# A change to a kernel

A Trainium2 kernel in raw Bass for eight cores. Each change is traced through the code before it is run; then its result is given, and at the end why.

## The inputs

From the reference program:

~~~python
kernel_name = 'mk_prb_d1_jaxref_1024_5ec320'
~~~

The reference program's inputs, by name, type and shape, before any split over the cores:

~~~text
L0_attn_x: float32 [4, 4096, 1024]
L0_attn_Wq: float32 [1024, 1024]
L0_attn_Wk: float32 [1024, 1024]
L0_attn_Wv: float32 [1024, 2048]
L0_attn_Wg: float32 [1024, 2048]
L0_attn_Wgk1: float32 [1024, 16]
L0_attn_Wgk2: float32 [16, 1024]
L0_attn_bgk2: float32 [1024]
L0_attn_Wo: float32 [2048, 1024]
L0_attn_rms_w: float32 [512]
L0_ffn_gate_W: float32 [1024, 4]
L0_ffn_gate_b: float32 [4]
L0_ffn_W1: float32 [4, 1024, 1024]
L0_ffn_b1: float32 [4, 1024]
L0_ffn_g1: float32 [4, 1024]
L0_ffn_be1: float32 [4, 1024]
L0_ffn_W2: float32 [4, 1024, 1024]
L0_ffn_b2: float32 [4, 1024]
L0_ffn_g2: float32 [4, 1024]
L0_ffn_be2: float32 [4, 1024]
~~~

## The kernel

This version passes the check below. Parts that the changes do not touch are left out, as marked.

~~~python
import numpy as np
import concourse.bass as bass
import concourse.mybir as mybir
from concourse.bass_utils import run_bass_kernel_spmd
F32 = mybir.dt.float32
BF16 = mybir.dt.bfloat16
ALU = mybir.AluOpType
ACT = mybir.ActivationFunctionType
AXL = mybir.AxisListType
D = 1024
DK = 1024
DV = 2048
H = 4
HDK = DK // H
HDV = DV // H
NE = 4
LR = 16
NDC = D // 128
NKC = DK // 128
NVC = DV // 128
CH = 128
GN = 16.0
LN16 = float(np.log(1.0 / GN))
EPS = 1e-5
class Cfg:
    def __init__(self, ST=1024, NST=2, NPST=2, debug=False, stop_after=None):
        self.ST = ST
        self.NST = NST
        self.NPST = NPST
        self.T = ST * NST
        self.P = ST * NPST
        self.NTC = ST // 128
        self.NBLK = ST // 512
        self.debug = debug
        self.stop_after = stop_after
class Sem:
    def __init__(self, h, name):
        self.h = h
        self.n = 0
        self.name = name
class Prog:
    ENGINES = ("sync", "scalar", "vector", "tensor", "gpsimd")
    def __init__(self):
        self.q = {e: [] for e in self.ENGINES}
    def emit(self, eng, fn, wait=(), inc=None, inck=1):
        wait = tuple((s, v) for (s, v) in wait if v > 0)
        for s, v in wait:
            assert v <= s.n, f"wait on future {s.name}: {v} > {s.n}"
        if inc is not None:
            inc.n += inck
        def run(e, fn=fn, wait=wait, inc=inc, inck=inck):
            for s, v in wait:
                e.wait_ge(s.h, v)
            r = fn(e)
            if inc is not None:
                r.then_inc(inc.h, inck)
        self.q[eng].append(run)
def _rearr(ap):
    return ap.rearrange("(c p) n -> p c n", p=128)
MM_TAGS = []
MM_BIR = {}
def build(cfg: Cfg):
# ... lines 63 to 66 left out
    ST, NTC, NBLK = cfg.ST, cfg.NTC, cfg.NBLK
    NCH = ST // CH
    dt = nc.dram_tensor
    x_tm = dt("x_tm", [cfg.T, D], F32, kind="ExternalInput").ap()
    xp_tm = dt("xp_tm", [cfg.P, D], F32, kind="ExternalInput").ap()
# ... lines 72 to 78 left out
    Wk_p = dt("Wk_p", [D, DK], F32, kind="ExternalInput").ap()
    Wv_p = dt("Wv_p", [D, DV], F32, kind="ExternalInput").ap()
    Wgk1_p = dt("Wgk1_p", [128, NDC * LR], F32, kind="ExternalInput").ap()
    Wgk2_p = dt("Wgk2_p", [LR, DK], F32, kind="ExternalInput").ap()
    bgk2c_p = dt("bgk2c_p", [128, NKC], F32, kind="ExternalInput").ap()
# ... lines 84 to 104 left out
        def dout(nm, shape, dtp):
            dbg[nm] = dt("dbg_" + nm, shape, dtp, kind="ExternalOutput").ap()
# ... lines 107 to 118 left out
    TOP = 224 * 1024 - 64
    arena = nc.alloc_sbuf_tensor("arena", [128, 207 * 1024], mybir.dt.uint8)
    BASE = nc.lookup_mloc(arena).addr
    cur = [BASE]
    offs = {}
    def alloc(name, shape, dtype, at=None):
        nbytes = int(np.prod(shape[1:])) * (2 if dtype == BF16 else 4)
        if at is None:
            a = (cur[0] + 31) // 32 * 32
            cur[0] = a + nbytes
        else:
            a = at
        assert a + nbytes <= TOP, f"SBUF overflow at {name}: {a + nbytes}"
        offs[name] = a
        return nc.alloc_sbuf_tensor_at(name, list(shape), dtype, offset=a)
    s_xn = alloc("s_xn", [128, NDC, ST], BF16)
    s_qg = alloc("s_qg", [128, NKC, ST], BF16)
    s_kd = alloc("s_kd", [128, NKC, ST], BF16)
    s_kgT = alloc("s_kgT", [128, NCH, NKC, 128], BF16)
    s_S = alloc("s_S", [128, NKC, HDV], BF16)
# ... lines 139 to 141 left out
    big0 = (cur[0] + 31) // 32 * 32
# ... lines 143 to 161 left out
    v0 = (cur[0] + 31) // 32 * 32
# ... lines 163 to 169 left out
    si0 = (cur[0] + 31) // 32 * 32
# ... lines 171 to 184 left out
    s_cols = alloc("s_cols", [128, 2, 8, NTC], F32)
    s_mcol = alloc("s_mcol", [128, 2, 4, NTC], F32)
    s_gsc = alloc("s_gsc", [128, 96], F32)
# ... lines 188 to 191 left out
    s_wgk1 = alloc("s_wgk1", [128, NDC, LR], BF16)
    s_gateW = alloc("s_gateW", [128, NDC, NE], BF16)
    s_rms = alloc("s_rms", [128, 4], F32)
    s_bgk = alloc("s_bgk", [128, NKC], F32)
# ... lines 196 to 201 left out
    s_cv = alloc("s_cv", [128, 3], F32)
    assert cur[0] <= BASE + 207 * 1024, f"SBUF arena overflow: {cur[0] - BASE}"
    print("SBUF used:", cur[0] - BASE)
    pa = nc.alloc_psum_tensor("pa", [128, 512], F32)
    pb = nc.alloc_psum_tensor("pb", [128, 512], F32)
    pc_ = nc.alloc_psum_tensor("pc", [128, 512], F32)
    pd = nc.alloc_psum_tensor("pd", [128, 512], F32)
    pf1 = nc.alloc_psum_tensor("pf1", [128, 1024], F32)
    pf2 = nc.alloc_psum_tensor("pf2", [128, 1024], F32)
    sem_ctx = []
    P = Prog()
    def mksem(name):
        cm = nc.semaphore(name)
        h = cm.__enter__()
        sem_ctx.append(cm)
        return Sem(h, name)
    gd = mksem("gd")
# ... lines 219 to 229 left out
    te = mksem("te")
    ve = mksem("ve")
    sc = mksem("sc")
    def slotv(i, c, n):
        return wslot[i][:, :].rearrange("p (c n) -> p c n", n=n)[:, 0:c, :]
    def g_op(fn, wait=()):
        P.emit("gpsimd", fn, wait=wait, inc=pl)
    def g_dma(dst_ap, src_ap, wait=(), sem=None):
        P.emit("gpsimd", lambda e, d=dst_ap, s=src_ap: e.dma_start(out=d, in_=s),
               wait=wait, inc=sem or gd, inck=16)
    def x_dma(dst_ap, src_ap, wait=()):
        P.emit("scalar", lambda e, d=dst_ap, s=src_ap: e.dma_start(out=d, in_=s),
               wait=wait, inc=xd, inck=16)
    def t_dma(dst_ap, src_ap, wait=()):
        P.emit("sync",
               lambda e, d=dst_ap, s=src_ap: e.dma_start(out=d, in_=s, transpose=True),
               wait=wait, inc=tp, inck=16)
    def mm(out, lhsT, rhs, start, stop, wait=(), inc=None):
        import sys as _sys
        tag = _sys._getframe(1).f_lineno
        wdesc = ",".join(f"{s.name}>={v}" for s, v in wait)
        def _do(e, o=out, l=lhsT, r=rhs, st=start, sp=stop, tag=tag, wd=wdesc):
            ret = e.matmul(out=o, lhsT=l, rhs=r, start=st, stop=sp)
            try:
                MM_BIR[ret.ins.name] = (tag, wd)
            except Exception:
                pass
            return ret
        P.emit("tensor", _do, wait=wait, inc=inc)
    def v_op(fn, wait=(), inc=None):
        P.emit("vector", fn, wait=tuple(wait) + ((ve, ve.n),), inc=inc or ve)
    def s_op(fn, wait=(), inc=None):
        P.emit("scalar", fn, wait=tuple(wait) + ((sc, sc.n),), inc=inc or sc)
    wu_i = [0]
    wu_freed = [None, None, None, None]
    def wu_next(dram_ap2d):
        i = wu_i[0] % 4
        wu_i[0] += 1
        r, ncol = dram_ap2d.shape
        w = [wu_freed[i]] if wu_freed[i] is not None else []
        g_dma(slotv(i, r // 128, ncol), _rearr(dram_ap2d), wait=w, sem=gsl[i])
        return i
    def wu_done(i):
        wu_freed[i] = (te, te.n)
    class Rot:
        def __init__(self, banks):
            self.banks = banks
            self.mark = [None] * len(banks)
            self.i = 0
        def next(self):
            b = self.i % len(self.banks)
            self.i += 1
            m = self.mark[b]
            return self.banks[b], ([m] if m is not None else [])
        def done(self, sem):
            b = (self.i - 1) % len(self.banks)
            self.mark[b] = (sem, sem.n)
    rot = Rot([pa, pb])
    rot2 = Rot([pc_, pd, pf2[:, 512:1024]])
# ... lines 289 to 296 left out
    cm = gd.n
    v_op(lambda e: e.memset(s_S[:, :, :], 0.0), wait=[(gd, cm)])
    ones1 = c_or1[0:1, 0:128]
    def stage_A_blk(x_src, t0, blk, cpar, load_w, sq_w=()):
        par = blk % 2
        bsl = s_xt[:, par, :, :]
        xnb = s_xntm[:, par, :, :]
        rows = x_src[t0 + blk * 512: t0 + (blk + 1) * 512, :]
        g_dma(bsl[:, :, :], _rearr(rows), wait=[(gx, gx.n)] + list(load_w), sem=gx)
        gw = gx.n
        q = s_cols[:, cpar]
        for i in range(4):
            tc = blk * 4 + i
            s_op(lambda e, b=bsl, xn=xnb, i=i, tc=tc: e.activation(
                out=xn[:, i, :], in_=b[:, i, :], func=ACT.Square,
                accum_out=s_ssq[:, 2, tc:tc + 1]),
                wait=[(gx, gw), (gd, cm)] +
                     (([(tg[par], tg[par].n)] + list(sq_w)) if i == 0 else []))
            v_op(lambda e, b=bsl, q=q, i=i, tc=tc: e.reduce_sum(
                out=q[:, 0, tc:tc + 1], in_=b[:, i, :], axis=AXL.X),
                wait=[(gx, gw)])
        t = slice(blk * 4, blk * 4 + 4)
        v_op(lambda e, q=q, t=t: e.tensor_scalar(
            out=q[:, 1, t], in0=q[:, 0, t], scalar1=1.0 / D, scalar2=None,
            op0=ALU.mult), wait=[(ve, ve.n)])
        v_op(lambda e, q=q, t=t: e.tensor_tensor(
            out=q[:, 2, t], in0=q[:, 1, t], in1=q[:, 1, t], op=ALU.mult))
        v_op(lambda e, q=q, t=t: e.scalar_tensor_tensor(
            out=q[:, 3, t], in0=s_ssq[:, 2, t], scalar=1.0 / D, in1=q[:, 2, t],
            op0=ALU.mult, op1=ALU.subtract), wait=[(sc, sc.n)])
        s_op(lambda e, q=q, t=t: e.activation(out=q[:, 4, t], in_=q[:, 3, t],
             func=ACT.Ln, bias=s_cv[:, 0:1]), wait=[(ve, ve.n)])
        s_op(lambda e, q=q, t=t: e.activation(out=q[:, 5, t], in_=q[:, 4, t],
             func=ACT.Exp, scale=-0.5))
        v_op(lambda e, q=q, t=t: e.scalar_tensor_tensor(
            out=q[:, 6, t], in0=q[:, 1, t], scalar=-1.0, in1=q[:, 5, t],
            op0=ALU.mult, op1=ALU.mult), wait=[(sc, sc.n)])
        v_op(lambda e, q=q, t=t: e.tensor_scalar(
            out=q[:, 7, t], in0=q[:, 5, t], scalar1=1.0, scalar2=None,
            op0=ALU.add))
        for i in range(4):
            tc = blk * 4 + i
            v_op(lambda e, q=q, i=i, tc=tc, b=bsl, xn=xnb: e.tensor_scalar(
                out=xn[:, i, :], in0=b[:, i, :],
                scalar1=q[:, 5, tc:tc + 1], scalar2=q[:, 6, tc:tc + 1],
                op0=ALU.mult, op1=ALU.add),
                wait=[(ve, ve.n)])
        return (par, xnb, blk, (ve, ve.n))
    def stage_A_xpose(blks, xn_free):
        xnm = []
        first = [xn_free] if xn_free is not None else []
        for par, xnb, blk, am in blks:
            for i in range(4):
                tc = blk * 4 + i
                P.emit("sync",
                       lambda e, tc=tc, i=i, xn=xnb:
                       e.dma_start(out=s_xn[:, :, tc * 128:(tc + 1) * 128],
                                   in_=xn[:, i, :].rearrange("p (c n) -> p c n", n=128),
                                   transpose=True),
                       wait=[am] + first, inc=tg[par], inck=16)
                first = []
            xnm.append((tg[par], tg[par].n))
        return xnm
    def stage_A(x_src, t0, cpar):
        blks = [stage_A_blk(x_src, t0, blk, cpar, ()) for blk in range(NBLK)]
        return stage_A_xpose(blks, None)
    b_done = [None]
    g_marks = [[]]
    wu_pref = [None]
    gtm = [None]
    wfm_pending = [None]
    def load_B_smalls(smalls, gate):
        wgk1d, wgk2d, bgk2d = smalls
        pre = [(gd, gd.n), (te, te.n), (sc, sc.n)]
        g_dma(s_wgk1[:, :, :],
              wgk1d.rearrange("p (c n) -> p c n", n=LR), wait=pre)
        g_dma(s_wgk2[:, :, :], wgk2d.rearrange("k (c n) -> k c n", n=128))
        g_dma(s_bgk[:, :], bgk2d)
        if gate:
            g_dma(s_gateW[:, :, :],
                  gateW.rearrange("p (c n) -> p c n", n=NE))
        return gd.n
    def stage_B(gw, gate, xnm, epar=0, stop=None, mid=None):
        if stop == "Bs":
            return None, None
        if gate:
            for tc in range(NTC):
                for dc in range(NDC):
                    mm(pf2[:, tc * 4:(tc + 1) * 4],
                       s_xn[:, dc, tc * 128:(tc + 1) * 128], s_gateW[:, dc, :],
                       start=(dc == 0), stop=False,
                       wait=[(gd, gw), xnm[tc // 4]] if dc == 0 else [])
                mm(pf2[:, tc * 4:(tc + 1) * 4], ones1, s_gateb[:, :],
                   start=False, stop=True, inc=te if tc == NTC - 1 else None)
            gtm[0] = (te, te.n)
        for blk in range(NBLK):
            ps, w0 = rot.next()
            for dc in range(NDC):
                mm(ps[0:16, :], s_wgk1[:, dc, :],
                   s_xn[:, dc, blk * 512:(blk + 1) * 512],
                   start=(dc == 0), stop=(dc == NDC - 1),
                   wait=(w0 + [(gd, gw), xnm[blk]]) if dc == 0 else [],
                   inc=te if dc == NDC - 1 else None)
            v_op(lambda e, ps=ps, blk=blk: e.tensor_copy(
                out=s_gk1[:, blk * 512:(blk + 1) * 512], in_=ps[0:16, :]),
                wait=[(te, te.n)])
            rot.done(ve)
        if stop == "B0":
            return None, None
        for kc in range(NKC):
            for blk in range(NBLK):
                ps, w0 = rot.next()
                bsl = slice(blk * 512, (blk + 1) * 512)
                mm(ps[:, :], s_wgk2[:, kc, :], s_gk1[:, bsl], start=True,
                   stop=True,
                   wait=w0 + ([(ve, ve.n)] if kc == 0 and blk == 0 else []),
                   inc=te)
                s_op(lambda e, ps=ps, kc=kc, bsl=bsl: e.activation(
                    out=s_sg[:, kc, bsl], in_=ps[:, :], func=ACT.Sigmoid,
                    bias=s_bgk[:, kc:kc + 1]),
                    wait=[(te, te.n)] + ([(gd, gw)] if kc == 0 and blk == 0 else []))
                rot.done(sc)
        if gate:
# ... lines 420 to 423 left out
            def gsl_(i):
                return g[:, i:st4:4]
# ... lines 426 to 451 left out
            s_op(lambda e: e.activation(out=g[:, 0:st4], in_=g[:, 0:st4],
                 func=ACT.Exp), wait=[(ve, ve.n)])
            s_op(lambda e: e.activation(out=g[:, st4 + 40:st4 + 40 + NTC],
                 in_=g[:, st4 + 40:st4 + 40 + NTC], func=ACT.Exp))
# ... lines 456 to 470 left out
            for tc in range(NTC):
                v_op(lambda e, tc=tc: e.tensor_scalar(
                    out=s_wc[:, tc, :], in0=g[:, tc * 4:(tc + 1) * 4],
                    scalar1=g[:, st4 + 48 + tc:st4 + 49 + tc], scalar2=None,
                    op0=ALU.mult), wait=[(ve, ve.n)])
            wfm_pending[0] = (ve, ve.n)
        if mid is not None:
# ... lines 478 to 480 left out
        for hf in range(2):
            s_op(lambda e, hf=hf: e.activation(
                out=s_bb[:, hf * 4:(hf + 1) * 4, :], in_=s_sg[:, hf * 4:(hf + 1) * 4, :],
                func=ACT.Ln),
                wait=[(xd, xd.n), (ve, ve.n)] if hf == 0 else [])
            lnm = sc.n
            for kc in range(hf * 4, (hf + 1) * 4):
                for c in range(NCH):
                    v_op(lambda e, kc=kc, c=c: e.tensor_tensor_scan(
                        out=s_bb[:, kc, c * 128:(c + 1) * 128],
                        data0=c_os[:, :], data1=s_bb[:, kc, c * 128:(c + 1) * 128],
                        initial=0.0, op0=ALU.mult, op1=ALU.add),
                        wait=[(sc, lnm)] if (kc == hf * 4 and c == 0) else [])
            bbok_h = ve.n
            s_op(lambda e, hf=hf: e.activation(
                out=s_Em[:, hf * 4:(hf + 1) * 4, :], in_=s_bb[:, hf * 4:(hf + 1) * 4, :],
                func=ACT.Exp, scale=-1.0 / GN),
                wait=[(ve, bbok_h)] + ([(te, te.n), (tp, tp.n)] if hf == 0 else []))
            emms.append((sc, sc.n))
            s_op(lambda e, hf=hf: e.activation(
# ... lines 501 to 503 left out
        for hf in range(2):
# ... lines 505 to 509 left out
        return eqms, emms
    def proj_fm(dst, Wd, gate_sb, eq_marks, jb_ok=None):
        first = True
        firstjb = [jb_ok] if jb_ok else []
# ... lines 514 to 521 left out
        for blk in range(NBLK):
            bsl = slice(blk * 512, (blk + 1) * 512)
            for kc in range(NKC):
# ... lines 525 to 527 left out
                for dc in range(NDC):
                    mm(ps[:, :],
                       slotv(slot, NDC, 512)[:, dc, k2 * 128:(k2 + 1) * 128],
                       s_xn[:, dc, bsl], start=(dc == 0), stop=(dc == NDC - 1),
                       wait=(w0 + [(gsl[slot], gws[half])] +
                             ([(ve, ve.n)] if first else [])) if dc == 0 else [],
                       inc=te if dc == NDC - 1 else None)
# ... lines 535 to 547 left out
                v_op(lambda e, jb=jb, kc=kc, bsl=bsl: e.tensor_tensor(
                    out=dst[:, kc, bsl], in0=jb, in1=gate_sb[:, kc, bsl],
                    op=ALU.mult), wait=[(sc, sc.n)])
                jbtt[hj] = (ve, ve.n)
            bmarks.append((ve, ve.n))
        wu_done(slots[0])
        wu_done(slots[1])
        return bmarks
    def proj_tm(dst, Wd, act, vm, pre_slot=None, ev_w=(), ded=None):
        first = True
        evw = list(ev_w)
        for q4 in range(4):
# ... lines 560 to 567 left out
            for tc in range(NTC):
                ps, w0 = rot.next()
                for dc in range(NDC):
                    mm(ps[:, :], s_xn[:, dc, tc * 128:(tc + 1) * 128],
                       wview[:, dc, :],
                       start=(dc == 0), stop=(dc == NDC - 1),
                       wait=(w0 + [gwait] +
                             ([vm] if first else [])) if dc == 0 else [],
                       inc=te if dc == NDC - 1 else None)
# ... lines 577 to 582 left out
                else:
                    s_op(lambda e, ps=ps, tc=tc, q4=q4: e.activation(
                        out=dst[:, tc, q4 * 512:(q4 + 1) * 512], in_=ps[:, :],
                        func=act), wait=[(te, te.n)] + evw)
                    evw = []
                    rot.done(sc)
            if slot is not None:
                wu_done(slot)
    def stage_C(prefix, eq_marks, em_marks, pre=(None, None),
                ded=(None, None), epar=0):
        vm = (te, te.n)
        proj_tm(s_v, Wv_p if prefix else Wv, None, vm, pre_slot=pre[0],
                ded=ded[0])
        if not prefix:
            proj_tm(s_silu, Wg, ACT.Silu, vm, pre_slot=pre[1],
                    ev_w=g_marks[0], ded=ded[1])
        qbm = None
        if not prefix:
            qbm = proj_fm(s_qg, Wq, s_Eq, eq_marks, jb_ok=eq_marks[1])
        kbm = proj_fm(s_kd, Wk_p if prefix else Wk, s_Em, em_marks,
                      jb_ok=None if not prefix else eq_marks[1])
        tpms = []
        for kc in range(NKC):
            prev_tp = tp.n
            for c in range(NCH):
                v_op(lambda e, kc=kc, c=c: e.tensor_scalar(
                    out=s_kgs[:, c * 128:(c + 1) * 128],
                    in0=s_kd[:, kc, c * 128:(c + 1) * 128],
                    scalar1=s_eb[:, epar, kc, c:c + 1], scalar2=None,
                    op0=ALU.mult),
                    wait=[(ve, ve.n), (tp, prev_tp)] +
                         ([eq_marks[1], (tg[0], tg[0].n), (tg[1], tg[1].n)]
                          if (kc == 0 and c == 0) else []))
            t_dma(s_kgT[:, :, kc, :],
                  s_kgs[:, 0:NCH * 128].rearrange("p (c n) -> p c n", n=128),
                  wait=[(ve, ve.n), (te, te.n), (sc, sc.n)])
            tpms.append((tp, tp.n))
        return tpms, qbm, kbm
    def stage_DE(prefix, tpms, qbm=None, kbm=None, epar=0):
        tp0 = tp.n
        xd0 = xd.n
# ... lines 624 to 647 left out
        def diag_build(c):
            for r in range(NKC):
                w0 = [] if dg_te[r] is None else [dg_te[r]]
                if c == 0 and r == 0:
                    w0 = w0 + [(sc, ebm)]
                v_op(lambda e, r=r, c=c: e.tensor_scalar(
                    out=s_diag[:, r, :], in0=c_idb[:, :],
                    scalar1=s_eb[:, epar, r, c:c + 1],
                    scalar2=None, op0=ALU.mult), wait=w0)
            return ve.n
        dgv = diag_build(0)
        for c in range(NCH):
            if not prefix:
                for h in range(H):
                    for k in range(2):
# ... lines 663 to 670 left out
                        mm(pf2[:, h * 128:(h + 1) * 128],
                           s_kd[:, kc, c * 128:(c + 1) * 128],
                           s_qg[:, kc, c * 128:(c + 1) * 128],
                           start=(k == 0), stop=(k == 1), wait=w0,
                           inc=te if k == 1 else None)
                atm = te.n
# ... lines 677 to 684 left out
                for h in range(H):
# ... lines 686 to 689 left out
                    mm(po[:, :], s_AT[:, h, :], s_v[:, c, h * 512:(h + 1) * 512],
                       start=True, stop=False, wait=w0)
                    for k in range(2):
                        kc = 2 * h + k
# ... lines 694 to 697 left out
                    v_op(lambda e, po=po, h=h: e.tensor_copy(
                        out=s_ogc[:, h * 512:(h + 1) * 512], in_=po[:, :]),
                        wait=[(te, teo)] + ([tpms[-1]] if (c == 0 and h == 0)
                                            else []))
                    rot.done(ve)
# ... lines 703 to 708 left out
            def state_rows(c=c):
                nonlocal scpy, dgv
                for r in range(NKC):
                    pS, w2 = rot2.next()
                    mm(pS[:, :], s_diag[:, r, :], s_S[:, r, :], start=True,
                       stop=False, wait=w2 + ([(ve, dgv)] if r == 0 else []))
                    mm(pS[:, :], s_kgT[:, c, r, :],
                       s_v[:, c, (r // 2) * 512:(r // 2 + 1) * 512],
                       start=False, stop=True,
                       wait=[tpms[r]] if c == 0 else [], inc=te)
                    dg_te[r] = (te, te.n)
                    s_op(lambda e, pS=pS, r=r: e.activation(
# ... lines 721 to 728 left out
            if not prefix:
# ... lines 730 to 737 left out
                for h in range(H):
                    v_op(lambda e, h=h: e.tensor_scalar(
                        out=s_ogc[:, h * 512:(h + 1) * 512],
                        in0=s_ogc[:, h * 512:(h + 1) * 512],
                        scalar1=s_gsc[:, 84 + h:85 + h], scalar2=None,
                        op0=ALU.mult), wait=[(sc, scm)] if h == 0 else [])
                    v_op(lambda e, h=h, c=c: e.tensor_tensor(
                        out=s_ogc[:, h * 512:(h + 1) * 512],
# ... lines 746 to 760 left out
                for q in range(4):
                    for vci in range(4):
                        vc = q * 4 + vci
                        for dmh in range(2):
# ... lines 765 to 773 left out
                            mm(pf1[:, dmh * 512:(dmh + 1) * 512], s_ogf[:, vc, :],
                               slotv(slots[q], 4, 1024)[:, vci,
                                                        dmh * 512:(dmh + 1) * 512],
                               start=(vc == 0), stop=(vc == 15), wait=w0,
                               inc=te if (vc == 15 and dmh == 1) else None)
                wom = (te, te.n)
                v_op(lambda e, c=c: e.tensor_copy(out=s_attn[:, c, :],
                     in_=pf1[:, :]), wait=[wom])
                f1m = (ve, ve.n)
                state_rows()
# ... lines 784 to 786 left out
    def ln_cols(par, wcol, prev_colread):
        q = s_mcol[:, par, :, :]
        v_op(lambda e, q=q, par=par: e.tensor_tensor(
            out=q[:, 0, :], in0=s_scol[:, par, :, 0], in1=s_scol[:, par, :, 1],
            op=ALU.add), wait=[(sc, sc.n)])
        scolread = (ve, ve.n)
        v_op(lambda e, q=q: e.tensor_scalar(out=q[:, 0, :], in0=q[:, 0, :],
# ... lines 794 to 800 left out
        s_op(lambda e, q=q: e.activation(out=q[:, 2, :], in_=q[:, 1, :],
             func=ACT.Ln, bias=s_cv[:, 0:1]), wait=[(ve, ve.n)])
        s_op(lambda e, q=q: e.activation(out=q[:, 2, :], in_=q[:, 2, :],
             func=ACT.Exp, scale=-0.5))
        if wcol is not None:
            for tc in range(NTC):
                v_op(lambda e, q=q, tc=tc: e.tensor_scalar(
                    out=q[:, 2, tc:tc + 1], in0=q[:, 2, tc:tc + 1],
                    scalar1=s_wc[:, tc, wcol:wcol + 1], scalar2=None,
                    op0=ALU.mult), wait=[(sc, sc.n)])
        v_op(lambda e, q=q: e.scalar_tensor_tensor(
            out=q[:, 3, :], in0=q[:, 0, :], scalar=-1.0, in1=q[:, 2, :],
            op0=ALU.mult, op1=ALU.mult), wait=[(sc, sc.n), (ve, ve.n)])
        return scolread, ssqread, (ve, ve.n)
    def z_phase(srcv, dstv, slot_a, slot_b, brow, par, evac_gate, first_w,
# ... lines 816 to 818 left out
        for tc in range(NTC):
            for half in range(2):
# ... lines 821 to 823 left out
                for dc in range(NDC):
# ... lines 825 to 829 left out
                    mm(ps[:, :], srcv[:, dc, tc * 128:(tc + 1) * 128],
                       slotv(slot, NDC, 512)[:, dc, :],
                       start=(dc == 0), stop=False, wait=w1_)
                mm(ps[:, :], ones1, brow[0:1, half * 512:(half + 1) * 512],
                   start=False, stop=True, inc=te)
# ... lines 835 to 847 left out
            s_op(lambda e, tc=tc: e.activation(out=s_jb[:, :], in_=dstv[:, tc, :],
                 func=ACT.Square, accum_out=s_ssq[:, par, tc:tc + 1]), wait=w3)
            evms.append((sc, sc.n))
        wu_done(slot_a)
        wu_done(slot_b)
        return evms, (te, te.n)
    def apply1(e, zv, hv, par, relu_gate, p2gate, p3gate):
        marks = []
        p2m = p3m = None
        for tc in range(NTC):
# ... lines 858 to 860 left out
            v_op(lambda e_, tc=tc, zv=zv: e_.tensor_scalar(
                out=zv[:, tc, :], in0=zv[:, tc, :],
                scalar1=s_mcol[:, par, 2, tc:tc + 1],
                scalar2=s_mcol[:, par, 3, tc:tc + 1],
                op0=ALU.mult, op1=ALU.add), wait=w1_)
            w2_ = [p2gate] if (tc == 0 and p2gate is not None) else []
            v_op(lambda e_, tc=tc, zv=zv: e_.tensor_tensor(
                out=zv[:, tc, :], in0=zv[:, tc, :], in1=s_bc1[:, :],
                op=ALU.mult), wait=w2_)
            if tc == NTC - 1:
                p2m = (ve, ve.n)
            w3_ = [p3gate] if (tc == 0 and p3gate is not None) else []
            v_op(lambda e_, tc=tc, zv=zv: e_.tensor_tensor(
                out=zv[:, tc, :], in0=zv[:, tc, :], in1=s_bc2[:, :],
                op=ALU.add), wait=w3_)
            if tc == NTC - 1:
                p3m = (ve, ve.n)
# ... lines 878 to 883 left out
    def apply2_mix(e, zv, par, p2gate):
        marks = []
        p2m = None
        for tc in range(NTC):
# ... lines 888 to 890 left out
            v_op(lambda e_, tc=tc, zv=zv: e_.tensor_scalar(
                out=zv[:, tc, :], in0=zv[:, tc, :],
                scalar1=s_mcol[:, par, 2, tc:tc + 1],
                scalar2=s_mcol[:, par, 3, tc:tc + 1],
                op0=ALU.mult, op1=ALU.add), wait=w1_)
            w2_ = [p2gate] if (tc == 0 and p2gate is not None) else []
            v_op(lambda e_, tc=tc, zv=zv: e_.tensor_tensor(
                out=zv[:, tc, :], in0=zv[:, tc, :], in1=s_bc1[:, :],
                op=ALU.mult), wait=w2_)
            if tc == NTC - 1:
                p2m = (ve, ve.n)
# ... lines 902 to 906 left out
    def stage_F(side=None):
        for tc in range(NTC):
            P.emit("tensor", lambda e, tc=tc: e.transpose(
                out=pf1[0:4, 0:128], in_=s_wc[:, tc, :], identity=c_idf[:, :]),
                wait=([wfm_pending[0]] if tc == 0 else []) + [(ve, ve.n)], inc=te)
            v_op(lambda e, tc=tc: e.tensor_copy(out=s_wfm[0:4, tc, :],
                 in_=pf1[0:4, 0:128]), wait=[(te, te.n)])
        g_dma(s_be2[:, :], be2r[:, :], wait=[(te, te.n), (gd, gd.n)])
        be2m = gd.n
        for tc in range(NTC):
            for half in range(2):
                ps, w0 = rot.next()
                mm(ps[:, :], s_wfm[0:4, tc, :],
                   s_be2[0:4, half * 512:(half + 1) * 512],
                   start=True, stop=True,
                   wait=w0 + ([(gd, be2m)]
                              if tc == 0 and half == 0 else []), inc=te)
                v_op(lambda e, ps=ps: e.tensor_copy(out=s_jb[:, 0:512],
# ... lines 925 to 943 left out
        def prepare(pi):
# ... lines 945 to 948 left out
            if kind == "z1":
                ra = s_rb[0:1, 0:1024] if par == 0 else s_rb2[0:1, :]
                g_dma(ra, b1r[e:e + 1, :], sem=gbr2[par], wait=[(te, te.n)])
                sa = wu_next(W1[e, :, 0:512])
                sb = wu_next(W1[e, :, 512:1024])
            else:
                ra = (s_rb[0:1, 1024:2048] if par == 0 else
                      s_diag[0:1, :, :].rearrange("p a b -> p (a b)")[0:1, 0:1024])
                g_dma(ra, b2r[e:e + 1, :], sem=gbr2[par], wait=[(te, te.n)])
                sa = wu_next(W2[e, :, 0:512])
                sb = wu_next(W2[e, :, 512:1024])
# ... lines 960 to 1012 left out
        for pi, (kind, e) in enumerate(phases):
            prepare(pi)
            prepare(pi + 1)
            emit_phase(pi)
            if kind == "z1" and e == 0:
                emit_tail("z1", 0)
            elif kind == "z2":
                if e + 1 < NE:
                    emit_tail("z1", e + 1)
                emit_tail("z2", e)
            if side is not None:
                side(pi)
    def stage_G(t0, cpar):
        gxm = [None, None]
        for tc in range(NTC):
            sl = tc % 2
            rows = x_tm[t0 + tc * 128: t0 + (tc + 1) * 128, :]
            x_dma(s_gx[:, sl, :].rearrange("p (c n) -> p c n", n=D),
                  rows.rearrange("(c p) n -> p c n", p=128),
                  wait=([gxm[sl]] if gxm[sl] else
                        [(te, te.n), (ve, ve.n), (sc, sc.n)]))
            s_op(lambda e, tc=tc: e.activation(
                out=s_cf[:, :], in_=s_attn[:, tc, :], func=ACT.Identity,
                bias=s_cols[:, cpar, 6, tc:tc + 1]),
                wait=[(ve, ve.n)])
            v_op(lambda e, sl=sl, tc=tc: e.scalar_tensor_tensor(
                out=s_jf[:, :], in0=s_gx[:, sl, :],
                scalar=s_cols[:, cpar, 7, tc:tc + 1],
                in1=s_cf[:, :], op0=ALU.mult, op1=ALU.add),
                wait=[(xd, xd.n), (ve, ve.n), (sc, sc.n)])
            gxm[sl] = (ve, ve.n)
            x_dma(out_d[t0 + tc * 128: t0 + (tc + 1) * 128, :], s_jf[:, :],
                  wait=[(ve, ve.n)])
        g_marks[0] = [(ve, ve.n), (xd, xd.n)]
    stop = cfg.stop_after
    stop_st = 0
    if stop and "@" in stop:
        stop, sst = stop.split("@")
        stop_st = int(sst)
    cpar_of = {}
    gi = 0
    for st in range(cfg.NPST):
        cpar_of[("p", st)] = gi % 2
        gi += 1
    for st in range(cfg.NST):
        cpar_of[("m", st)] = gi % 2
        gi += 1
    xnm = stage_A(xp_tm, 0, cpar_of[("p", 0)])
    pend_pDE = [None]
    def emit_pend_pDE():
        if pend_pDE[0] is not None:
            stage_DE(True, pend_pDE[0][0], epar=pend_pDE[0][1])
            pend_pDE[0] = None
    for st in range(cfg.NPST):
        cpar = cpar_of[("p", st)]
        pv = wu_next(Wv_p[:, 0:512])
        gw_ = load_B_smalls((Wgk1_p, Wgk2_p, bgk2c_p), gate=False)
        r_ = stage_B(gw_, gate=False, xnm=xnm, epar=cpar)
        eqm, emm = r_
        tpms, qbm_, kbm_ = stage_C(True, eqm, emm, pre=(pv, None), epar=cpar)
        sqw = [(ve, ve.n)]
        if st + 1 < cfg.NPST:
            nsrc, nt0, ncp = xp_tm, (st + 1) * ST, cpar_of[("p", st + 1)]
        else:
            nsrc, nt0, ncp = x_tm, 0, cpar_of[("m", 0)]
        blks = [stage_A_blk(nsrc, nt0, b, ncp, (), sq_w=sqw)
                for b in range(NBLK)]
        xnm = stage_A_xpose(blks, (te, te.n))
        stage_DE(True, tpms, epar=cpar)
    pend_G = [None]
    def emit_pend_G():
        emit_pend_pDE()
        if pend_G[0] is not None:
            stage_G(*pend_G[0])
            pend_G[0] = None
    for st in range(cfg.NST):
        t0 = st * ST
        cpar = cpar_of[("m", st)]
        if wu_pref[0] is not None:
            dedv = wu_pref[0]
            wu_pref[0] = None
            pv = pg2 = None
        else:
            dedv = (None, None)
            pv = wu_next(Wv[:, 0:512])
            pg2 = wu_next(Wg[:, 0:512])
        gw_ = load_B_smalls((Wgk1, Wgk2, bgk2c), gate=True)
        if stop == "A" and st >= stop_st:
            break
        r_ = stage_B(gw_, gate=True, xnm=xnm,
                     stop=stop if (stop in ("Bw1", "Bw2", "Bw3", "Bs", "B0", "B1",
                                            "B2", "B3", "B4") and st >= stop_st)
                     else None, mid=emit_pend_G, epar=cpar)
        if stop in ("B", "Bw1", "Bw2", "Bw3", "Bs", "B0", "B1", "B2", "B3", "B4") \
                and st >= stop_st:
            break
        eqm, emm = r_
        tpms, qbm_, kbm_ = stage_C(False, eqm, emm, pre=(pv, pg2), ded=dedv,
                                   epar=cpar)
        if stop == "C" and st >= stop_st:
            break
        stage_DE(False, tpms, qbm_, kbm_, epar=cpar)
        if stop == "D" and st >= stop_st:
            break
        side = None
        if st + 1 < cfg.NST:
            demark = [(te, te.n), (ve, ve.n)]
            nt0, ncp = (st + 1) * ST, cpar_of[("m", st + 1)]
            nA = [None, None]
            xnm_n = [None]
            a0 = [None]
            def side(pi, demark=demark, nt0=nt0, ncp=ncp, nA=nA, xnm_n=xnm_n,
                     a0=a0):
                if pi == 1:
                    nA[0] = stage_A_blk(x_tm, nt0, 0, ncp, demark)
                    a0[0] = [(ve, ve.n), (sc, sc.n), (te, te.n)]
                elif pi == 3:
                    if NBLK > 1:
                        nA[1] = stage_A_blk(x_tm, nt0, 1, ncp, demark)
                    g_dma(s_w4[:, :, :], _rearr(Wv[:, 0:512]),
                          wait=a0[0], sem=gs4)
                elif pi == 5:
                    xnm_n[0] = stage_A_xpose(nA[:NBLK], (te, te.n))
                    g_dma(s_w5[:, :, :], _rearr(Wg[:, 0:512]),
                          wait=[(tg[0], tg[0].n), (te, te.n)], sem=gs5)
                    wu_pref[0] = ((s_w4, (gs4, gs4.n)),
                                  (s_w5, (gs5, gs5.n)))
# ... lines 1140 to 1146 left out
    if cfg.debug:
# ... lines 1148 to 1174 left out
        first = True
        for nm, ap in pairs:
            if nm in dbg and nm in valid:
                x_dma(dbg[nm], ap, wait=allw if first else [])
                first = False
    P.emit("sync", lambda e: e.nop(),
           wait=[(xd, xd.n), (gd, gd.n), (tp, tp.n), (gx, gx.n), (gbc, gbc.n),
                 (gbr, gbr.n)] + [(s, s.n) for s in gsl] + [(s, s.n) for s in tg]
                + [(s, s.n) for s in gbr2])
    with nc.Block() as block:
        @block.sync
        def _(eng):
            for f in P.q["sync"]:
                f(eng)
        @block.scalar
        def _(eng):
            for f in P.q["scalar"]:
                f(eng)
        @block.vector
        def _(eng):
            for f in P.q["vector"]:
                f(eng)
        @block.tensor
        def _(eng):
            for f in P.q["tensor"]:
                f(eng)
        @block.gpsimd
        def _(eng):
            for f in P.q["gpsimd"]:
                f(eng)
    for cm in sem_ctx:
        cm.__exit__(None, None, None)
    return nc
def _consts():
    import ml_dtypes
    identf = np.eye(128, dtype=np.float32)
    identb = np.eye(128).astype(ml_dtypes.bfloat16)
    maskU = np.triu(np.ones((128, 128), dtype=np.float32))
    onesrow = np.ones((1, 512), dtype=ml_dtypes.bfloat16)
    onescan = np.ones((128, 128), dtype=np.float32)
    cvals = np.zeros((128, 3), np.float32)
    cvals[:, 0] = EPS
    cvals[:, 1] = LN16
    cvals[:, 2] = 1.0
    return identf, identb, maskU, onesrow, onescan, cvals
def _pk(w):
    n = w.shape[1]
    return np.ascontiguousarray(
        w.reshape(NDC, 128, n).transpose(1, 0, 2).reshape(128, NDC * n))
def make_inputs(core, cfg, inp):
    x = np.asarray(inp["L0_attn_x"])
    b, hh = core // 2, core % 2
    T = cfg.T
# ... lines 1228 to 1237 left out
    def bc(a):
        return np.ascontiguousarray(np.broadcast_to(a[:, None, :], (NE, 128, D)))
# ... lines 1240 to 1275 left out
def kernel(**inp):
    cfg = Cfg()
    nc = build(cfg)
    in_maps = [make_inputs(c, cfg, inp) for c in range(8)]
    res = run_bass_kernel_spmd(nc, in_maps, core_ids=list(range(8)))
    out = np.empty((4, 4096, D), np.float32)
    for c in range(8):
        b, hh = c // 2, c % 2
        out[b, hh * cfg.T:(hh + 1) * cfg.T, :] = res.results[c]["out"]
    return out
~~~

## The check

Each version is built for the chip and then run in the instruction-level simulator with its race detector on. The run must end, and the outputs must be finite and agree with the reference within bounds. A version can fail by a data race, a semaphore race, a deadlock, NaN or inf, wrong values, a read of memory that it has not written, or a refusal by the build. The simulator fills memory that was never written with NaN and refuses most reads of bytes that still belong to an earlier tile.

## Change 1, to the kernel above

~~~diff
--- before.py
+++ after.py
@@ -360,6 +360,307 @@
     def stage_A(x_src, t0, cpar):
         blks = [stage_A_blk(x_src, t0, blk, cpar, ()) for blk in range(NBLK)]
         return stage_A_xpose(blks, None)
+    def V(fn, wait=()):
+        P.emit("vector", fn, wait=wait, inc=ve)
+        return (ve, ve.n)
+    def A(fn, wait=()):
+        P.emit("scalar", fn, wait=wait, inc=sc)
+        return (sc, sc.n)
+    def SPX(dst, src_ap, wait, sem):
+        P.emit("sync",
+               lambda e, d=dst, s=src_ap: e.dma_start(out=d, in_=s, transpose=True),
+               wait=wait, inc=sem, inck=16)
+        return (sem, sem.n)
+    def stage_P():
+        NB = cfg.P // 512
+        NCK = cfg.P // 128
+        p_wk = alloc("p_wk", [128, NDC, DK], BF16, at=offs["s_xn"])
+        p_x = alloc("p_x", [128, 4, D], F32, at=offs["s_qg"])
+        p_xT = alloc("p_xT", [128, 2, NDC, 512], BF16, at=offs["s_kd"])
+        p_kd = alloc("p_kd", [128, 2, 4, NKC, 128], BF16, at=offs["s_kgT"])
+        p_L = alloc("p_L", [128, 2, NKC, 512], F32, at=big0)
+        p_wv = alloc("p_wv", [128, H, NDC, HDV], BF16, at=big0)
+        p_xtm = alloc("p_xtm", [128, NCK, D], BF16, at=offs["s_w0"])
+        p_kdT = alloc("p_kdT", [128, NCK, DK], BF16, at=v0)
+        p_MT = alloc("p_MT", [128, NDC, DK], BF16, at=si0)
+        p_E = alloc("p_E", [128, NKC, 512], BF16, at=si0 + 16384)
+        p_gk1 = alloc("p_gk1", [16, 512], BF16, at=si0 + 24576)
+        p_wgk2 = alloc("p_wgk2", [16, NKC, 128], BF16, at=si0 + 24576 + 1024)
+        p_ones = alloc("p_ones", [128, 512], F32, at=si0 + 24576 + 3072)
+        xs = [mksem(f"px{i}") for i in range(4)]
+        pw = mksem("pw")
+        pwv = [mksem(f"pwv{i}") for i in range(H)]
+        xts = [mksem(f"pxt{i}") for i in range(2)]
+        kts = [mksem(f"pkt{i}") for i in range(2)]
+        order = [b * 4 + i for b in reversed(range(NB)) for i in range(4)]
+        nrm_tok = {}
+        x_tok = {}
+        def load_x(n):
+            c = order[n]
+            sl = n % 4
+            w = [nrm_tok[order[n - 4]]] if n >= 4 else []
+            g_dma(p_x[:, sl, :], xp_tm[c * 128:(c + 1) * 128, :], wait=w, sem=xs[sl])
+            x_tok[c] = (xs[sl], xs[sl].n)
+        for n in range(4):
+            load_x(n)
+        g_dma(s_wgk1[:, :, :], Wgk1_p.rearrange("p (c n) -> p c n", n=LR), sem=pw)
+        g_dma(p_wgk2[:, :, :], Wgk2_p.rearrange("k (c n) -> k c n", n=128), sem=pw)
+        g_dma(s_bgk[:, :], bgk2c_p, sem=pw)
+        pwn = (pw, pw.n)
+        pwk = mksem("pwk")
+        g_dma(p_wk[:, :, :], _rearr(Wk_p), sem=pwk)
+        pwkn = (pwk, pwk.n)
+        st_bn = s_mcol[:, :, :, :].rearrange("p a b c -> p (a b c)")
+        mv = s_cols[:, 0].rearrange("p a b -> p (a b)")
+        rs = s_cols[:, 1].rearrange("p a b -> p (a b)")
+        nbg = s_gsc[:, 0:8]
+        carry = s_gsc[:, 8:16]
+        nb = s_gsc[:, 16:32]
+        cst = [(gd, cm)]
+        tk_nbg = V(lambda e: e.tensor_scalar(out=nbg, in0=s_bgk[:, :], scalar1=-1.0,
+                                             scalar2=None, op0=ALU.mult), wait=[pwn])
+        tk_ones = V(lambda e: e.memset(p_ones[:, :], 1.0))
+        xT_tok = {}
+        k_te = {}
+        def LN(b):
+            cs = [b * 4 + i for i in range(4)]
+            lnt = {}
+            def stats(i):
+                c = cs[i]
+                sl = order.index(c) % 4
+                o = sl * 12
+                V(lambda e: e.bn_stats(out=st_bn[:, o:o + 6], in_=p_x[:, sl, 0:512]),
+                  wait=[x_tok[c]])
+                t = V(lambda e: e.bn_stats(out=st_bn[:, o + 6:o + 12],
+                                           in_=p_x[:, sl, 512:1024]))
+                ta = V(lambda e: e.bn_aggr(out=mv[:, 2 * c:2 * c + 2],
+                                           in_=st_bn[:, o:o + 12]), wait=[t])
+                A(lambda e: e.activation(out=rs[:, c:c + 1], in_=mv[:, 2 * c + 1:2 * c + 2],
+                                         func=ACT.Ln, bias=s_cv[:, 0:1]), wait=[ta] + cst)
+                t2 = A(lambda e: e.activation(out=rs[:, c:c + 1], in_=rs[:, c:c + 1],
+                                              func=ACT.Exp, scale=-0.5), wait=[(sc, sc.n)])
+                lnt[i] = (ta, t2)
+            def norm(i):
+                c = cs[i]
+                sl = order.index(c) % 4
+                ta, t2 = lnt[i]
+                t = V(lambda e: e.scalar_tensor_tensor(
+                    out=rs[:, 16 + c:17 + c], in0=mv[:, 2 * c:2 * c + 1], scalar=-1.0,
+                    in1=rs[:, c:c + 1], op0=ALU.mult, op1=ALU.mult), wait=[t2, ta])
+                nrm_tok[c] = A(lambda e: e.activation(
+                    out=p_xtm[:, c, :], in_=p_x[:, sl, :], func=ACT.Identity,
+                    scale=rs[:, c:c + 1], bias=rs[:, 16 + c:17 + c]), wait=[t, x_tok[c]])
+            stats(0)
+            stats(1)
+            norm(0)
+            stats(2)
+            norm(1)
+            stats(3)
+            norm(2)
+            norm(3)
+        def XP(b):
+            cs = [b * 4 + i for i in range(4)]
+            par = b % 2
+            w0 = [k_te[b + 2]] if b + 2 in k_te else []
+            w0 = w0 + [(xts[par], xts[par].n)]
+            for i in range(4):
+                c = cs[i]
+                SPX(p_xT[:, par, :, i * 128:(i + 1) * 128],
+                    p_xtm[:, c, :].rearrange("p (c n) -> p c n", n=128),
+                    [nrm_tok[c]] + w0, xts[par])
+                w0 = []
+            xT_tok[b] = (xts[par], xts[par].n)
+        def after_ln_loads(b):
+            n0 = (NB - 1 - b) * 4 + 4
+            for n in range(n0, min(n0 + 4, NCK)):
+                load_x(n)
+        rg = Rot([pc_, pd])
+        rk = Rot([pa, pb])
+        L_tok = {}
+        def gk(b):
+            par = b % 2
+            ps, w0 = rg.next()
+            for dc in range(NDC):
+                mm(ps[0:16, :], s_wgk1[:, dc, :], p_xT[:, par, dc, :],
+                   start=(dc == 0), stop=(dc == NDC - 1),
+                   wait=(w0 + [pwn, xT_tok[b]]) if dc == 0 else [],
+                   inc=te if dc == NDC - 1 else None)
+            t1 = V(lambda e, ps=ps: e.tensor_copy(out=p_gk1[:, :], in_=ps[0:16, :]),
+                   wait=[(te, te.n)])
+            rg.done(ve)
+            evs = []
+            for kc in range(NKC):
+                ps, w0 = rg.next()
+                mm(ps[:, :], p_wgk2[:, kc, :], p_gk1[:, :], start=True, stop=True,
+                   wait=w0 + [t1], inc=te)
+                evs.append(A(lambda e, ps=ps, kc=kc: e.activation(
+                    out=p_L[:, par, kc, :], in_=ps[:, :], func=ACT.Exp, scale=-1.0,
+                    bias=nbg[:, kc:kc + 1]), wait=[(te, te.n), tk_nbg]))
+                rg.done(sc)
+            lt = []
+            for hf in range(2):
+                lt.append(A(lambda e, hf=hf: e.activation(
+                    out=p_L[:, par, hf * 4:hf * 4 + 4, :],
+                    in_=p_L[:, par, hf * 4:hf * 4 + 4, :], func=ACT.Ln,
+                    bias=s_cv[:, 2:3]), wait=[evs[hf * 4 + 3]]))
+            L_tok[b] = lt
+        E_tok = {}
+        nb_tok = {}
+        kd_tok = {}
+        def scan(b):
+            par = b % 2
+            for kc in range(NKC):
+                t = V(lambda e, kc=kc: e.tensor_tensor_scan(
+                    out=p_L[:, par, kc, :], data0=p_ones[:, :], data1=p_L[:, par, kc, :],
+                    initial=0.0, op0=ALU.mult, op1=ALU.add),
+                    wait=[L_tok[b][kc // 4], tk_ones])
+            last = p_L[:, par, :, 511:512].rearrange("p a b -> p (a b)")
+            if b == NB - 1:
+                t = V(lambda e: e.tensor_copy(out=carry, in_=last), wait=[t])
+            else:
+                t = V(lambda e: e.tensor_tensor(out=carry, in0=carry, in1=last, op=ALU.add),
+                      wait=[t])
+            nb_tok[b] = V(lambda e: e.tensor_scalar(
+                out=nb[:, par * 8:par * 8 + 8], in0=carry, scalar1=-1.0 / GN,
+                scalar2=None, op0=ALU.mult),
+                wait=[t] + ([E_tok[b + 2][-1]] if b + 2 in E_tok else []))
+        def E(b):
+            par = b % 2
+            E_tok[b] = []
+            for kc in range(NKC):
+                E_tok[b].append(A(lambda e, kc=kc: e.activation(
+                    out=p_E[:, kc, :], in_=p_L[:, par, kc, :], func=ACT.Exp,
+                    scale=1.0 / GN, bias=nb[:, par * 8 + kc:par * 8 + kc + 1]),
+                    wait=[nb_tok[b]] + ([kd_tok[b + 1][kc]] if b + 1 in kd_tok else [])))
+        kdT_tok = {}
+        def K(b):
+            par = b % 2
+            kd_tok[b] = []
+            for kc in range(NKC):
+                ps, w0 = rk.next()
+                for dc in range(NDC):
+                    mm(ps[:, :], p_wk[:, dc, kc * 128:(kc + 1) * 128], p_xT[:, par, dc, :],
+                       start=(dc == 0), stop=(dc == NDC - 1),
+                       wait=(w0 + [pwkn, xT_tok[b]]) if dc == 0 else [],
+                       inc=te if dc == NDC - 1 else None)
+                tv = V(lambda e, ps=ps, kc=kc: e.tensor_tensor(
+                    out=p_kd[:, par, :, kc, :],
+                    in0=ps[:, :].rearrange("p (c n) -> p c n", n=128),
+                    in1=p_E[:, kc, :].rearrange("p (c n) -> p c n", n=128),
+                    op=ALU.mult),
+                    wait=[(te, te.n), E_tok[b][kc]] +
+                    ([kdT_tok[b + 2]] if kc == 0 and b + 2 in kdT_tok else []))
+                kd_tok[b].append(tv)
+                rk.done(ve)
+            k_te[b] = (te, te.n)
+        def KT(b):
+            par = b % 2
+            for i in range(4):
+                c = b * 4 + i
+                SPX(p_kdT[:, c, :].rearrange("p (c n) -> p c n", n=128),
+                    p_kd[:, par, i, :, :],
+                    [kd_tok[b][-1], (kts[par], kts[par].n)] if i == 0 else [], kts[par])
+            kdT_tok[b] = (kts[par], kts[par].n)
+        mb0 = [pf1[:, 0:512], pf1[:, 512:1024], pf2[:, 0:512], pf2[:, 512:1024]]
+        mb1 = [pa, pb, pc_, pd]
+        def M(p, banks, blks, first, last, w):
+            j, q = p // 2, p % 2
+            for b in blks:
+                for i in range(4):
+                    c = b * 4 + i
+                    for u in range(4):
+                        ci = q * 4 + u
+                        fin = last and b == blks[-1] and i == 3
+                        ww = []
+                        if i == 0 and u == 0:
+                            ww = [kdT_tok[b]]
+                            if b == blks[0]:
+                                ww = ww + list(w)
+                        mm(banks[u][:, :], p_xtm[:, c, ci * 128:(ci + 1) * 128],
+                           p_kdT[:, c, j * 512:(j + 1) * 512],
+                           start=(first and b == blks[0] and i == 0), stop=fin,
+                           wait=ww, inc=te if fin else None)
+            out = []
+            if last:
+                for u in range(4):
+                    ci = q * 4 + u
+                    tt = (te, te.n - 3 + u)
+                    f = A if u % 2 == 0 else V
+                    if u % 2 == 0:
+                        out.append(A(lambda e, u=u, ci=ci: e.activation(
+                            out=p_MT[:, ci, j * 512:(j + 1) * 512], in_=banks[u][:, :],
+                            func=ACT.Identity), wait=[tt]))
+                    else:
+                        out.append(V(lambda e, u=u, ci=ci: e.tensor_copy(
+                            out=p_MT[:, ci, j * 512:(j + 1) * 512], in_=banks[u][:, :]),
+                            wait=[tt]))
+            return out
+        LN(3)
+        XP(3)
+        after_ln_loads(3)
+        gk(3)
+        LN(2)
+        XP(2)
+        after_ln_loads(2)
+        scan(3)
+        E(3)
+        gk(2)
+        LN(1)
+        after_ln_loads(1)
+        scan(2)
+        K(3)
+        XP(1)
+        KT(3)
+        E(2)
+        gk(1)
+        LN(0)
+        scan(1)
+        K(2)
+        XP(0)
+        KT(2)
+        E(1)
+        M(0, mb0, [3], True, False, [])
+        gk(0)
+        scan(0)
+        K(1)
+        KT(1)
+        E(0)
+        M(0, mb0, [2], False, False, [])
+        wv_w = [E_tok[0][-1]]
+        for h in range(H):
+            g_dma(p_wv[:, h, :, :], _rearr(Wv_p[:, h * HDV:(h + 1) * HDV]), wait=wv_w,
+                  sem=pwv[h])
+        K(0)
+        KT(0)
+        M(0, mb0, [1], False, False, [])
+        pdone = {"k": (te, te.n), "x": nrm_tok[3]}
+        ev = M(0, mb0, [0], False, True, [])
+        nxt = stage_P_next(pdone)
+        every = list(reversed(range(NB)))
+        ev += M(1, mb1, every, True, True, [rg.mark[0], rg.mark[1], rk.mark[0], rk.mark[1]])
+        ev2 = M(2, mb0, every, True, True, ev[0:4])
+        ev3 = M(3, mb1, every, True, True, ev[4:8])
+        m_done = (te, te.n)
+        def S(kc, bank, w):
+            h = kc // 2
+            for ci in range(NDC):
+                mm(bank[:, :], p_MT[:, ci, kc * 128:(kc + 1) * 128], p_wv[:, h, ci, :],
+                   start=(ci == 0), stop=(ci == NDC - 1),
+                   wait=(list(w) + [(pwv[h], 16)]) if ci == 0 else [],
+                   inc=te if ci == NDC - 1 else None)
+            tt = (te, te.n)
+            return A(lambda e: e.activation(out=s_S[:, kc, :], in_=bank[:, :],
+                                            func=ACT.Identity), wait=[tt])
+        sv = [None] * NKC
+        for kc in range(4):
+            sv[kc] = S(kc, mb0[kc], ev2 + ev[4:8])
+        for kc in range(4, NKC):
+            sv[kc] = S(kc, mb0[kc - 4], [sv[kc - 4]] + (ev3 if kc == 4 else []))
+        for r in (rot, rot2):
+            r.mark = [None] * len(r.banks)
+        rot.mark = [ev3[0], ev3[1]]
+        rot2.mark = [ev3[2], ev3[3], sv[7]]
+        return nxt, m_done, sv
     b_done = [None]
     g_marks = [[]]
     wu_pref = [None]
@@ -1057,31 +1358,16 @@
     for st in range(cfg.NST):
         cpar_of[("m", st)] = gi % 2
         gi += 1
-    xnm = stage_A(xp_tm, 0, cpar_of[("p", 0)])
-    pend_pDE = [None]
-    def emit_pend_pDE():
-        if pend_pDE[0] is not None:
-            stage_DE(True, pend_pDE[0][0], epar=pend_pDE[0][1])
-            pend_pDE[0] = None
-    for st in range(cfg.NPST):
-        cpar = cpar_of[("p", st)]
-        pv = wu_next(Wv_p[:, 0:512])
-        gw_ = load_B_smalls((Wgk1_p, Wgk2_p, bgk2c_p), gate=False)
-        r_ = stage_B(gw_, gate=False, xnm=xnm, epar=cpar)
-        eqm, emm = r_
-        tpms, qbm_, kbm_ = stage_C(True, eqm, emm, pre=(pv, None), epar=cpar)
-        sqw = [(ve, ve.n)]
-        if st + 1 < cfg.NPST:
-            nsrc, nt0, ncp = xp_tm, (st + 1) * ST, cpar_of[("p", st + 1)]
-        else:
-            nsrc, nt0, ncp = x_tm, 0, cpar_of[("m", 0)]
-        blks = [stage_A_blk(nsrc, nt0, b, ncp, (), sq_w=sqw)
+    xn_box = [None]
+    def stage_P_next(pdone):
+        ncp = cpar_of[("m", 0)]
+        return [stage_A_blk(x_tm, 0, b, ncp, [pdone["x"], (ve, ve.n)],
+                            sq_w=[pdone["k"], (te, te.n)])
                 for b in range(NBLK)]
-        xnm = stage_A_xpose(blks, (te, te.n))
-        stage_DE(True, tpms, epar=cpar)
+    blks0, m_done, s_ev = stage_P()
+    xnm = stage_A_xpose(blks0, s_ev[7])
     pend_G = [None]
     def emit_pend_G():
-        emit_pend_pDE()
         if pend_G[0] is not None:
             stage_G(*pend_G[0])
             pend_G[0] = None
~~~

### Trace

1. The diff, in order.
   - Hunk 1 adds the helpers `V`, `A` and `SPX`, and `stage_P`. They use ve, sc and the new semaphores px0-3, pw, pwk, pwv0-3, pxt0-1 and pkt0-1, and all eight PSUM banks.
   - It adds overlays: `p_wk` on s_xn, `p_x` on s_qg, `p_xT` on s_kd, `p_kd` on s_kgT, `p_L`/`p_wv` at big0, `p_xtm` at `offs["s_w0"]`, `p_kdT` at v0, and `p_MT`/`p_E`/`p_gk1`/`p_wgk2`/`p_ones` from si0.
   - Hunk 2 removes the prefix loop (stages A, B, C, DE over xp_tm) and its `wu_next(Wv_p...)`/`wu_done` traffic. It adds `stage_P_next`, then `blks0, m_done, s_ev = stage_P()` and the transposes gated on `s_ev[7]`.

2. Overlay sizes per partition. p_wk is 8*1024*2 = 16384, equal to s_xn. p_x is 4*1024*4 = 16384, equal to s_qg. p_xT is 2*8*512*2 = 16384, equal to s_kd. p_kd is 16384, equal to s_kgT. p_L and p_wv are 32768 each. p_xtm is 16*1024*2 = 32768. The p_ones overlay ends at si0 + 27648 + 2048 = si0 + 29696. No overlay moves `cur`, so the arena total does not grow.

3. Input stream. `order` is 12..15, 8..11, 4..7, 0..3. Load n >= 4 waits `nrm_tok[order[n-4]]`, so slot 0 takes chunk 8 only after the norm of chunk 12. Does the second use of `st_bn[:, 0:12]` collide with the earlier bn_aggr? The new bn_stats waits x_tok[8], whose load waited for nrm_tok[12], which waited on ta of chunk 12. That chain orders it.

4. Same-engine dependencies, since `V` and `A` drop the self-wait that `v_op` and `s_op` add. The Trainium skill's Vector engine page says that its DRAIN does not make a same-engine read-after-write safe. bn_aggr waits t, the Exp waits the Ln through `(sc, sc.n)`, the scan waits L_tok, the carry op waits the last scan, and nb waits the carry. The in-place Ln waits `evs[hf*4+3]`. These reads are covered.

5. p_xT parity. XP(1) waits `k_te[3]`, set by K(3), and K(3) follows gk(3) on the tensor queue, where matmuls complete in program order. XP(0) waits k_te[2] likewise. p_E in block 2 waits kd_tok[3][kc]. p_kd in K(1) waits kdT_tok[3]. K(0) waits kdT_tok[2]. All have a token.

6. p_L against p_wv: `wv_w = [E_tok[0][-1]]` is the last Exp reading p_L, after all scans. S waits `(pwv[h], 16)`, one 16-count DMA per semaphore. Ordered.

7. PSUM. M(0) holds pf1 and pf2 in four banks, opened at block 3 with `start` and closed at block 0, while K and gk use pa-pd. M(1) waits the four marks of rg and rk. M(2) waits ev[0:4], M(3) waits ev[4:8]. In the last round `te.n - 3 + u` names the four closing increments, one per bank. S(0..3) on mb0 wait ev2, and S(4..7) wait their predecessor on the bank. No two engines meet on a bank.

8. `stage_P_next`. s_cols[:, 0] is reused, since cpar of ("m", 0) is 2 % 2 = 0. The gx load waits nrm_tok[3], so all mv reads are past. The scalar Square waits the K count and te. Where s_xt and s_xntm lie is left out; the tokens given fit homes on p_x and p_xT, but the printed lines do not show it.

9. The weight slots. p_xtm starts at `offs["s_w0"]` and spans 32 KiB, the size of four `wslot` buffers of 8*512*2 = 8192 bytes. The lines defining wslot are left out, but the name and the size place s_w0 as slot 0. Readers of p_xtm are XP and every M call: `mm(banks[u][:, :], p_xtm[:, c, ci * 128:(ci + 1) * 128], ...)`. M(1), M(2) and M(3) each walk all 16 chunks, so M(3) reads chunks 0 to 3 near its very end.

10. Who next writes slot 0? In the main loop with st = 0, `wu_pref[0]` is None, so `pv = wu_next(Wv[:, 0:512])` and `pg2 = wu_next(Wg[:, 0:512])` run. `wu_i[0]` is still 0, as the removed loop no longer calls wu_next, so these take slots 0 and 1. Their wait is `w = [wu_freed[i]] if wu_freed[i] is not None else []`. Does anything set wu_freed? `stage_P` never calls `wu_done` and never stores into `wu_freed`. `m_done` is taken by the caller and used nowhere in the changed lines. The wait list is empty for both.

11. Does the gpsimd queue itself delay them enough? The preceding entries are the four p_wv loads (wait E_tok[0][-1]), then the two stage_A_blk loads. Block 0 waits nrm_tok[3] and ve after M(0)'s evictions. Block 1 waits gx and the ve count after block 0's Vector work. Block 0's first Square waits te as it stood after M(0). None of these waits names a count of M(1), M(2) or M(3), which are emitted after `nxt = stage_P_next(pdone)`. The `pre` list in `load_B_smalls` holds te.n, but its DMAs are emitted after the two wu_next DMAs and hold back nothing before them.

12. Numbers. Slot 0 is p_xtm chunks 0 to 3 (4*2048 = 8192 bytes) and slot 1 is chunks 4 to 7. The Wv DMA may issue once block 1 of x_tm has been issued, while M(1) has just begun 4*16 = 64 matmuls and M(2) and M(3) have 128 more behind it. M walks blocks 3, 2, 1, 0, so chunks 0 to 7 are read last in each pass. Nothing orders the write after those reads. If it lands early, the state matrix would also be built from Wv and Wg bytes.

13. Remaining places. s_xn transposes wait s_ev[7], after all K reads of p_wk. s_v evictions in stage_C come after later te counts. rot and rot2 marks name the evictions on pa, pb, pc, pd and pf2's upper half; rot2 gets sv[7]. These close.

14. Forecast. The overlays, PSUM banks and token chains inside stage_P look sound. The exit from it is not: two weight DMAs into slots 0 and 1 overwrite p_xtm with no wait on the matmuls that still read it. The missing edge exists on every schedule, so the race detector should report it before any output is compared. The one uncertainty is the unseen wslot layout. A data race is expected.

Verdict before the run: it fails with a data race (chance of passing: 6 in 100).

### Result

The version failed with a data race.

~~~text
RaceCondition: Single-core race (core 0)
WRITE(s_w0_63) without proper synchronization with prior op READ(p_xtm_107) which is PE instruction #433, but this WRITE is only synchronized with PE instructions through #384. The current op is SDMA packets on SWDGE queue 0 (qPoolDynamic) engines 0,1,2,3,4,5,6,7,8,9,10,11,12,13,14,15 (#34 on engine 0).
Prior Instruction I-9197 :  PE Matmult out=[dt.float32@pa_set:[[512, 128], [1, 512]]] in=[dt.bfloat16@p_kdT_108_set:[[16384, 128], [1, 512]], dt.bfloat16@p_xtm_107_set+512:[[16384, 128], [1, 128]]] start_tensor_calc=False stop_tensor_calc=False tile_size=(128, 128) tile_position=(0, 0) 
Current Instruction I-16142 :  PL DMACopy out=[dt.bfloat16@s_w0_63_set:[[4096, 128], [512, 8], [1, 512]]] in=[dt.float32@Wv_set:[[2048, 128], [262144, 8], [1, 512]]] queue=qPoolDynamic mode=Copy oob_is_err=True cce_op=AluOpType.bypass single_packet=False ant_dge_precooked=False  update:S[gs0]+=16
~~~

## Trying a fix

Steps 10 to 12 found it: the message's write to `s_w0_63` (gs0) is the Wv load of slot 0. The PE read, on `pa` with `p_xtm_107` at +512 (chunk 0, `ci` 4), is in M(1). All four slots need `m_done`, the count closing M(3).

~~~diff
--- before.py
+++ after.py
@@ -1366,4 +1366,5 @@
                 for b in range(NBLK)]
     blks0, m_done, s_ev = stage_P()
+    wu_freed[:] = [m_done] * 4
     xnm = stage_A_xpose(blks0, s_ev[7])
     pend_G = [None]
~~~

Each slot's first `wu_next` now waits for the last M(3) matmul, so every PE read of `p_xtm` precedes the overwrite. The later x_tm loads and the p_wv loads are queued before that wait, and M(3) needs nothing queued behind it, so no deadlock should arise. The remaining risk is a second race at the homes of left-out buffers such as `s_xt` or `s_xntm`, which the first fault may have hidden; the printed tokens make that less likely. Chance of passing: 83 in 100.

The patched version passed the check.

The run confirms that `wu_freed[:] = [m_done] * 4` orders the overwrite after the reads; the patched version was not run on a chip. It cures the fault and gives up only the overlap of the first Wv and Wg loads with M(1) to M(3). "All four slots need `m_done`" is too strong: stage C comes after `load_B_smalls`, whose `(te, te.n)` already holds the gpsimd queue; the marks on slots 2 and 3 are redundant.

## Why change 1 failed

The deciding rule, that a write must be ordered after another engine's earlier reads of its bytes, by its own wait or by one that its queue has already passed, comes from the code and the message. Before the change the slots were protected because `wu_done` stored a te count for a slot after the last matmul that read it, and the next `wu_next` on that slot waited for it. A chip is exposed too: engines and DMA queues synchronise only through semaphores, so new weights can replace operands still to be read. Actual corruption there: not run.

The trace in hindsight. The forecast was right. Steps 9 to 12 decided it. Step 9 inferred the slot layout from left-out lines; the message confirms slot 0, while the place of slot 1 on chunks 4 to 7 stays inferred. Step 12 has no support for "while M(1) has just begun": block 1's load needs `(ve, ve.n)` after block 0's statistics and normalisation, and nothing fixes how far M(1) is by then. Step 8 left the homes of `s_xt` and `s_xntm` open; the passing run of the patched version shows no conflict there in the simulator.

To carry over. When a new phase overlays buffers owned by a slot allocator and bypasses its release call, check that the allocator's first use of each overlaid buffer after the phase is ordered after the phase's last access to it, by its own wait or by an earlier one on the same queue. A returned completion mark that nothing consumes is a hint that this order may be missing, not a fault in itself.
